# A change to a kernel

A Trainium2 kernel in Tile. Each change is traced through the code before it is run; then its result is given, and at the end why.

## The inputs

From the reference program:

~~~python
kernel_name = 'mk_gps_d1_gnn_r8_cf39e1'
~~~

The reference program's inputs, by name, type and shape:

~~~text
x: float32 [12500, 256]
src: int32 [200000]
dst: int32 [200000]
edge_weight: float32 [200000]
L0_gnn_W: float32 [256, 256]
L0_gnn_b: float32 [256]
L0_mix_Wqkv: float32 [1536, 256]
L0_mix_Wout: float32 [256, 512]
L0_mix_bout: float32 [256]
L0_ffn_gate_w: float32 [256, 8]
L0_ffn_gate_b: float32 [8]
L0_ffn_w1: float32 [8, 256, 1024]
L0_ffn_b1: float32 [8, 1024]
L0_ffn_w2: float32 [8, 1024, 256]
L0_ffn_b2: float32 [8, 256]
~~~

## The kernel

This version passes the check below. Parts that the changes do not touch are left out, as marked.

~~~python
from contextlib import ExitStack
import concourse.bass as bass
import concourse.tile as tile
from concourse import mybir
from concourse.bass import ds
from concourse._compat import with_exitstack
F32 = mybir.dt.float32
F32R = mybir.dt.float32r
BF = mybir.dt.bfloat16
I32 = mybir.dt.int32
AF = mybir.ActivationFunctionType
OP = mybir.AluOpType
AX = mybir.AxisListType
PSUM = bass.MemoryType.PSUM
DRAM = bass.MemoryType.DRAM
Off = bass.IndirectOffsetOnAxis
N, D, NE = 12500, 256, 200000
H, DH = 8, 64
E, F, CAP = 8, 1024, 1954
EPS = 1e-5
B = 118
NB = -(-N // B)
NL = N - (NB - 1) * B
NP = NB * B
NS = -(-NB // 4) * 4
EB = 125
# ... lines 27 to 36 left out
RW = 2 * D + 2
ES = 2048
JR = 256
NOJOB = E * ES
RBR = NOJOB + JR
NJ = (N + 8 * (JR - 1)) // JR + 1
HOT = 4096.0
BIG = 1.0e6
FMAX = 3.4028234663852886e38
MAGIC = 12582912.0
@with_exitstack
def gps_layer(ctx: ExitStack, tc: tile.TileContext, x, src, dst, ew, gW, gb, Wqkv, Wout, bout,
              gate_w, gate_b, w1, b1, w2, b2, out):
    nc = tc.nc
    V, S, G, T, SY = nc.vector, nc.scalar, nc.gpsimd, nc.tensor, nc.sync
    ctx.enter_context(tc.manual_schedule())
    cst = ctx.enter_context(tc.tile_pool(name="cst", bufs=1))
# ... lines 54 to 56 left out
    b1_d = dram.tile([E, 128, F // 128], F32, name="b1_d")
# ... lines 58 to 60 left out
    rb_d = dram.tile([RBR, RW], F32, name="rb_d")
    def bcast(ap, p, n, off=0):
        return bass.AP(tensor=ap.tensor, offset=ap.offset + off, ap=[[0, p], [1, n]])
    dif = cst.tile([128, 128], I32, name="dif")
    G.iota(dif, pattern=[[1, 128]], base=0, channel_multiplier=-1)
    ident = cst.tile([128, 128], F32, name="ident")
    V.tensor_scalar(ident, dif, 0.0, None, op0=OP.is_equal)
    identb = cst.tile([128, 128], BF, name="identb")
    V.tensor_copy(identb, ident)
    lows = cst.tile([128, 128], BF, name="lows")
    V.tensor_scalar(lows, dif, 0.0, None, op0=OP.is_gt)
    V.scalar_tensor_tensor(lows, identb, HOT, lows, op0=OP.mult, op1=OP.add)
    lowi = cst.tile([128, 128], BF, name="lowi")
    V.tensor_scalar(lowi, dif, 0.0, None, op0=OP.is_ge)
# ... lines 75 to 77 left out
    G.iota(iof, pattern=[[1, 128]], base=0, channel_multiplier=0, allow_small_or_imprecise_dtypes=True)
    io4 = cst.tile([128, 128, 4], BF, name="io4")
    V.tensor_copy(io4, iof[:, :, None].to_broadcast([128, 128, 4]))
    ut_i = cst.tile([128, CT, CT + 1], I32, name="ut_i")
    G.iota(ut_i, pattern=[[-1, CT], [1, CT + 1]], base=0, channel_multiplier=0)
    U = cst.tile([128, CT, CT + 1], BF, name="U")
    V.tensor_scalar(U, ut_i, 0.0, None, op0=OP.is_gt)
    brow = cst.tile([2, 2, D], F32, name="brow")
    for k, a in enumerate((gb, bout)):
# ... lines 87 to 92 left out
    V.tensor_copy(first, ident[:2, :1])
    V.tensor_tensor(brow[:, 1], brow[:, 0], bh, op=OP.subtract)
    V.tensor_tensor(brow[:, 0], bh, brow[:, 1], op=OP.subtract)
    V.scalar_tensor_tensor(bhl, brow[:, 0], first, brow[:, 1], op0=OP.mult, op1=OP.add)
    ones2 = cst.tile([2, 128], F32R, name="ones2")
    V.tensor_copy(ones2, onesb[:2])
# ... lines 99 to 102 left out
    def split(hi, lo, v):
        S.activation(hi, v, AF.Copy)
        V.tensor_tensor(lo, v, hi, op=OP.subtract)
    HL = ((0, 0), (0, 1), (1, 0))
    def mul3(p, lhs, rhs, first=True, last=True):
        for i, (h, k) in enumerate(HL):
            for c in range(2):
                T.matmul(p, lhs(h, c), rhs(k, c), start=(first and i == 0 and c == 0), stop=(last and i == 2 and c == 1))
    Mw = cst.tile([128, 2, 2, D], F32R, name="Mw")
    ga = ctx.enter_context(tc.tile_pool(name="ga", bufs=2))
    zr = ga.tile([128, 1024], F32, name="zr", bufs=1)
    G.memset(zr, 0.0)
    def zero_fill(v):
        v = v.rearrange("a b -> (a b)").rearrange("(p q) -> p q", p=128)
        per = v.shape[1]
        for q in range(0, per, 1024):
            n = min(per, q + 1024) - q
            SY.dma_start(v[:, q:q + n], zr[:, :n])
            yield
# ... lines 122 to 127 left out
    with tc.tile_pool(name="pw", bufs=2) as pw, tc.tile_pool(name="pwp", bufs=2, space=PSUM) as pwp:
# ... lines 129 to 134 left out
        V.tensor_copy(cent, ident)
        for h in range(2):
            hs = slice(h * 64, h * 64 + 64)
# ... lines 138 to 140 left out
        for a in range(2):
            p = pwp.tile([128, 2, 128], F32, name="p")
            for c in range(2):
                T.transpose(p[:, c, :], wg[:, a, c * 128:(c + 1) * 128], ident)
            split(WgT[:, 0, :, a * 128:(a + 1) * 128], WgT[:, 1, :, a * 128:(a + 1) * 128], p)
        for a in range(4):
            p = pwp.tile([128, 2, 128], F32, name="p")
            for c in range(2):
                T.transpose(p[:, c, :], wo[:, c, a * 128:(a + 1) * 128], ident)
            S.activation(WoT[:, a, :], p.rearrange("p a b -> p (a b)"), AF.Copy)
        for a in range(8):
            p = pwp.tile([128, 2, 128], F32, name="p")
            for c in range(2):
                T.matmul(p[:, c, :], wkv[:, a, c * 128:(c + 1) * 128], cent, start=True, stop=True)
            split(WkvT[:, 0, :, a * 128:(a + 1) * 128], WkvT[:, 1, :, a * 128:(a + 1) * 128], p)
        b1r = pw.tile([E * F // 128, 128], F32, name="b1r")
        SY.dma_start(b1r, b1.rearrange("e (f p) -> (e f) p", p=128))
        pb = pwp.tile([128, 2, 128], F32, name="p")
        T.transpose(pb[:, 0, :64], b1r, ident[:64, :64])
        b1t = pw.tile([128, E, F // 128], F32, name="b1t")
        S.activation(b1t.rearrange("p a b -> p (a b)"), pb[:, 0, :64], AF.Copy)
        SY.dma_start(b1_d.rearrange("e p f -> p e f"), b1t)
        b2r = pw.tile([E, D], F32, name="b2r")
        SY.dma_start(b2r, b2)
        b2h = pw.tile([E, 2, D], F32R, name="b2h")
        split(b2h[:, 0], b2h[:, 1], b2r)
# ... lines 167 to 173 left out
    with tc.tile_pool(name="ep0", bufs=1) as ep0:
        si = ep0.tile([EB, EC], I32, name="si")
        di = ep0.tile([EB, EC], I32, name="di")
# ... lines 177 to 181 left out
        V.tensor_scalar(sb, sf, 1.0 / B, -(B - 1) / (2 * B), op0=OP.mult, op1=OP.add)
        V.tensor_scalar(sb, sb, MAGIC, None, op0=OP.add)
        V.tensor_scalar(sb, sb, MAGIC, None, op0=OP.subtract)
        V.tensor_copy(sbh, sb)
        V.scalar_tensor_tensor(sf, sb, -float(B), sf, op0=OP.mult, op1=OP.add)
        V.tensor_copy(key, di)
        V.scalar_tensor_tensor(key, key, 128.0, sf, op0=OP.mult, op1=OP.add)
# ... lines 189 to 194 left out
    for k in range(2):
        G.iota(lbase[:, k:k + 1], pattern=[[1, 1]], base=0, channel_multiplier=2 * LROW[k],
               allow_small_or_imprecise_dtypes=True)
    scst = ecst.enter_context(ExitStack())
    so = scst.enter_context(tc.tile_pool(name="so", bufs=2))
# ... lines 200 to 203 left out
    def sort_one(c):
        cs = slice(c * CT, (c + 1) * CT)
        O[c] = so.tile([EB, 4, NS, 4], BF, name="O", bufs=5)
        V.tensor_tensor(O[c], io4[:EB, None, :NS].to_broadcast([EB, 4, NS, 4]), wide(sbh[:, cs], NS),
                        op=OP.is_equal)
    def sort_hot(c):
        k = int(c >= CH[0])
        pf = sps.tile([NS, CT + 1], F32, name="pq")
        for t in range(CT):
            T.matmul(pf, O[c][:, t // 4, :, t % 4], U[:EB, t, :], start=(t == 0), stop=(t == CT - 1))
        cc[c] = so.tile([NS, CT], BF, name="cc")
        S.activation(cc[c], pf[:, :CT], AF.Copy)
        oi[c] = so.tile([NS, 1], I32, name="oi", bufs=6)
        of = so.tile([NS, 1], F32, name="of")
        V.tensor_scalar(of, cnt[:, 0:1], float(LCAP[k]), 2.0, op0=OP.min, op1=OP.mult)
# ... lines 219 to 227 left out
    def sort_count(c):
        cb[c] = so.tile([EB, 4, NS, 4], BF, name="cb")
        for g in range(4):
            pc = sps.tile([EB, 4, NS], F32, name="pc")
            T.matmul(pc, lows[:EB, :EB], O[c][:, g].rearrange("p s t -> p t s"), start=True, stop=False)
            for t in range(4):
                T.matmul(pc[:, t, :], cc[c][:, 4 * g + t:4 * g + t + 1].to_broadcast([NS, EB]),
                         identb[:NS, :NS], start=False, stop=(t == 3))
            S.activation(cb[c][:, g].rearrange("p s t -> p t s"), pc, AF.Relu, bias=nhot[:EB])
    def sort_rank(c):
        cs = slice(c * CT, (c + 1) * CT)
        f2 = so.tile([EB, 4, NS // 2, 4], BF, name="f2")
        V.tensor_tensor(f2, cb[c][:, :, :NS // 2], cb.pop(c)[:, :, NS // 2:], op=OP.add)
        f4 = so.tile([EB, 4, NS // 4, 4], BF, name="f4")
        V.tensor_tensor(f4, f2[:, :, :NS // 4], f2[:, :, NS // 4:], op=OP.add)
        rk = so.tile([EB, CT], BF, name="rk")
        with nc.allow_low_precision("one term of the sum is not zero"):
            V.tensor_reduce(rk.rearrange("p (g t) -> p g t", t=4), f4.rearrange("p g s t -> p g t s"),
                            axis=AX.X, op=OP.add)
        R = so.tile([EB, 4, RC, 4], BF, name="R")
        V.tensor_tensor(R, io4[:EB, None, :RC].to_broadcast([EB, 4, RC, 4]), wide(rk, RC), op=OP.is_equal)
        Rm[c] = so.tile([EB, 4, 4, RC, 2], F32, name="Rm", bufs=3)
        Rv = R.rearrange("p g r t -> p g t r")
        for k, m in ((0, key), (1, wv)):
            V.tensor_tensor(Rm[c][:, :, :, :, k], Rv,
                            m[:, cs].rearrange("p (g t) -> p g t", t=4)[:, :, :, None].to_broadcast([EB, 4, 4, RC]),
                            op=OP.mult)
    def sort_wide(c):
        Of[c] = so.tile([EB, 4, 4, NS], F32, name="Of")
        S.activation(Of[c].rearrange("p g t s -> p g s t"), O.pop(c), AF.Copy)
    def sort_place(c):
        pm = sps.tile([NS, RC, 2], F32, name="pq")
        for t in range(CT):
            T.matmul(pm, Of[c][:, t // 4, t % 4, :], Rm[c][:, t // 4, t % 4], start=(t == 0), stop=(t == CT - 1))
        ms = so.tile([NS, RC, 2], F32, name="ms", bufs=3)
        S.activation(ms, pm, AF.Copy)
        return ms
    def sort_store(c, ms):
        G.indirect_dma_start(out=L_d[int(c >= CH[0])][:, :], out_offset=Off(ap=oi.pop(c)[:, :1], axis=1),
                             in_=ms.rearrange("p a b -> p (a b)"), in_offset=None)
    def sort_gen():
        pf, ms = {}, {}
        for i in range(NCH + 5):
            if 0 <= i - 5 < NCH:
                sort_store(i - 5, ms.pop(i - 5))
            if i < NCH:
                sort_one(i)
            if 0 <= i - 1 < NCH:
                sort_sum(i - 1, pf.pop(i - 1))
# ... lines 277 to 279 left out
            yield max(0, i - 4)
# ... lines 281 to 286 left out
            yield max(0, i - 4)
    sg = sort_gen()
    with tc.tile_pool(name="zp", bufs=2) as zp, tc.tile_pool(name="zps", bufs=2, space=PSUM) as zps:
        xg, mv, rs, xn, zs, pt, px = {}, {}, {}, {}, {}, {}, {}
# ... lines 291 to 300 left out
        def z_stats(g):
# ... lines 302 to 311 left out
            S.activation(rs[g][:, 0, :nb], mv[g][:, :nb, 1], AF.Sqrt, bias=epsc[:B])
        def z_norm(g):
            nb = min(4, NB - g)
            r = rs.pop(g)
            V.reciprocal(r[:, 0, :nb], r[:, 0, :nb])
            V.scalar_tensor_tensor(r[:, 1, :nb], mv.pop(g)[:, :nb, 0], -1.0, r[:, 0, :nb], op0=OP.mult, op1=OP.mult)
            xn[g] = zp.tile([B, 4, D], F32, name="xn")
            for b in range(nb):
                S.activation(xn[g][:, b], xg[g][:, b], AF.Identity, bias=r[:, 1, b:b + 1], scale=r[:, 0, b:b + 1])
            xg.pop(g)
            zs[g] = zp.tile([B, 4, D], F32, name="zs")
        def z_turn(b):
            p = zps.tile([128, 2, B], F32, name="pt")
            for c in range(2):
                T.transpose(p[:, c, :], xn[b // 4 * 4][:, b % 4, c * 128:(c + 1) * 128], ident[:B, :B])
            pt[b] = zp.tile([128, 2, 2, B], F32R, name="xt", bufs=5)
            S.activation(pt[b][:, 0], p, AF.Copy)
            px[b] = p
        def z_low(b):
            V.tensor_tensor(pt[b][:, 1], px.pop(b), pt[b][:, 0], op=OP.subtract)
            SY.dma_start(xt_d[b], pt[b].rearrange("p h a b -> p (h a b)").bitcast(F32))
        def z_mul(b):
            g, j = b // 4 * 4, b % 4
            pz = zps.tile([B, D], F32, name="pz")
            t = pt.pop(b)
            mul3(pz, lambda h, c: t[:, h, c, :], lambda h, c: WgT[:, h, c, :])
            S.activation(zs[g][:, j], pz, AF.Copy)
            if b == NB - 1 or j == 3:
                nb = min(4, NB - g)
                SY.dma_start(z_d[g * B:(g + nb) * B].rearrange("(b p) d -> p b d", p=B), zs[g][:, :nb])
        def z_gen():
            z_load(0)
            z_load(4)
            for i in range(NB + 9):
                if i % 4 == 0 and i < NB:
                    z_stats(i)
                if i % 4 == 2 and 0 <= i - 2 < NB:
                    z_norm(i - 2)
                if 0 <= i - 8 < NB:
                    z_mul(i - 8)
                if 0 <= i - 6 < NB:
                    z_low(i - 6)
                if 0 <= i - 5 < NB:
                    z_turn(i - 5)
                yield
# ... lines 357 to 362 stand in the diff
            pass
    at = wcst.enter_context(tc.tile_pool(name="at", bufs=2, side="right"))
    aps = ctx.enter_context(tc.tile_pool(name="aps", bufs=1, space=PSUM))
    ml, gt, sel, acc, old = {}, {}, {}, {}, {}
    LEAD = 10
    now = dict(P=0.0, E=0.0, V=0.0, A=0.0)
    def spend(cost):
        for k, c in zip("EVA", cost):
            if c:
                now[k] = max(now[k], now["P"]) + c
    def fits(cost):
        return all(now[k] <= now["P"] + 1500 for k, c in zip("EVA", cost) if c)
    class Stream:
        def __init__(self, gen):
            self.gen, self.cost, self.done = gen, (0, 0, 0), False
        def step(self):
            c = next(self.gen, "end")
            if c == "end":
                self.done = True
                return False
            if c is None:
                return False
            spend(c)
            return True
    def lists(k, q):
        tb = TB[k]
        ng = min(GB, NB - q * GB)
        mt = ml[k, "mt", q] = ga.tile([128, GB, tb, 2], F32, name="mt", padded_shape=[128, GB, max(TB), 2])
        lv = bass.AP(tensor=L_d[k].tensor, offset=L_d[k].offset + q * GB * LROW[k] * 2,
                     ap=[[2 * tb, 128], [2 * LROW[k], ng], [1, 2 * tb]])
        SY.dma_start(mt[:, :ng].rearrange("p a b c -> p a (b c)"), lv)
        ki = ga.tile([128, GB, tb], I32, name="ki", padded_shape=[128, GB, max(TB)])
        V.tensor_copy(ki[:, :ng], mt[:, :ng, :, 0])
        ds_ = ml[k, "dst", q] = ga.tile([128, GB, tb], I32, name="dsti", padded_shape=[128, GB, max(TB)])
        V.tensor_scalar(ds_[:, :ng], ki[:, :ng], 7, None, op0=OP.logical_shift_right)
        V.tensor_scalar(ki[:, :ng], ki[:, :ng], 127, None, op0=OP.bitwise_and)
        sl = ml[k, "sl", q] = ga.tile([128, GB, tb], F32, name="sl", padded_shape=[128, GB, max(TB)])
        V.tensor_copy(sl[:, :ng], ki[:, :ng])
    def fetch(k, i):
        b, t = divmod(i, TB[k])
        q, j = divmod(b, GB)
        gt[i] = ga.tile([128, D], F32, name="g", bufs=LEAD + 2)
        G.indirect_dma_start(out=gt[i], out_offset=None, in_=z_d[:, :],
                             in_offset=Off(ap=ml[k, "dst", q][:, j, t:t + 1], axis=0))
        now["P"] = max(now["P"], now["E"] - 8000, now["V"] - 8000) + 1045
    def select(k, i):
        b, t = divmod(i, TB[k])
        q, j = divmod(b, GB)
        sel[i] = ga.tile([128, B], F32, name="s1", bufs=5)
        V.tensor_scalar(sel[i], iof[:, :B], ml[k, "sl", q][:, j, t:t + 1], ml[k, "mt", q][:, j, t, 1:2],
                        op0=OP.is_equal, op1=OP.mult)
# ... lines 414 to 424 left out
    def keep(b):
        e = ga.tile([B, D], F32, name="new", bufs=3)
        V.tensor_tensor(e, acc.pop(b), old.pop(b), op=OP.add)
        SY.dma_start(e1_d[b * B:(b + 1) * B], e)
        spend((0, 340, 0))
    def gather(k, pool, nacc, beside):
# ... lines 431 to 439 left out
        for i in range(nt):
            q, r = divmod(i, GB * tb)
# ... lines 442 to 447 left out
            b, t = divmod(i, tb)
            if t == 0:
                if b + 2 < NB:
                    load_old(k, b + 2)
                acc[b] = pool.tile([B, D], F32, name="acc", bufs=nacc)
            T.matmul(acc[b], sel.pop(i), gt.pop(i), start=(t == 0), stop=(t == tb - 1))
# ... lines 454 to 461 left out
    def attn_gen():
        dots = aps.tile([128, 4, 128], F32, name="dots")
        xt, sq, kv, ss = {}, {}, {}, {}
        def load(b):
            xt[b] = at.tile([128, 2, 2, B], F32R, name="axt", bufs=4)
            SY.dma_start(xt[b].rearrange("p h a b -> p (h a b)").bitcast(F32), xt_d[b])
        def half(b, u):
            if u == 0:
                kv[b] = at.tile([B, 2, 512], F32, name="kv", bufs=3)
                sq[b] = at.tile([B, 16, DH], F32, name="sq")
            p = aps.tile([B, 512], F32, name="kvp", bufs=2)
            mul3(p, lambda h, c: xt[b][:, h, c, :], lambda h, c: WkvT[:, h, c, u * 512:(u + 1) * 512])
            S.activation(sq[b][:, u * 8:u * 8 + 8, :].rearrange("p a b -> p (a b)"), p, AF.Square)
            S.activation(kv[b][:, u], p, AF.Copy)
        def var(b):
            ss[b] = at.tile([B, 16], F32, name="ss")
            V.tensor_reduce(ss[b], sq.pop(b), axis=AX.X, op=OP.add)
            V.tensor_scalar(ss[b], ss[b], 1.0 / DH, EPS, op0=OP.mult, op1=OP.add)
            V.tensor_tensor(ss[b][:, :8], ss[b][:, :8], ss[b][:, 8:], op=OP.mult)
            S.activation(ss[b][:, :8], ss[b][:, :8], AF.Sqrt)
        def scale(b):
            s = ss.pop(b)
            V.reciprocal(s[:, :8], s[:, :8])
            v = kv[b][:, 1].rearrange("p (a b) -> p a b", a=8)
            V.tensor_tensor(v, v, s[:, :8, None].to_broadcast([B, 8, DH]), op=OP.mult)
        def dot(b, hh):
            for h in hh:
                hs = slice(h * 128, h * 128 + 128)
                T.matmul(dots[:, h, :], kv[b][:, 0, hs], kv[b][:, 1, hs], start=(b == 0 and h == 0),
                         stop=(b == NB - 1 and h == 3), skip_group_check=True)
        load(0)
        load(1)
        for i in range(NB + 2):
            if i + 2 < NB:
                load(i + 2)
            if i < NB:
                half(i, 0)
            yield (1330, 0, 1050)
            if 0 <= i - 1 < NB:
                var(i - 1)
            yield (0, 1300, 100)
            if 0 <= i - 2 < NB:
                dot(i - 2, (0, 1))
            yield (440, 0, 0)
            if i < NB:
                half(i, 1)
            yield (1330, 0, 1050)
            if 0 <= i - 1 < NB:
                scale(i - 1)
            yield (0, 650, 0)
            if 0 <= i - 2 < NB:
                dot(i - 2, (2, 3))
            yield (440, 0, 0)
        db = at.tile([128, 4, 128], F32, name="db", bufs=1)
        V.memset(db, 0.0)
        for u in range(2):
            us = slice(u * 64, u * 64 + 64)
            S.activation(db[us, :, us], dots[us, :, us], AF.Copy, scale=1.0 / N)
        Tt = at.tile([128, 4, D], F32, name="Tt", bufs=1)
        yield (0, 0, 0)
        for h in range(4):
            p = aps.tile([128, D], F32, name="kvp", bufs=2)
            T.matmul(p, db[:, h, :], Wq[:, h, :], start=True, stop=True)
            S.activation(Tt[:, h, :], p, AF.Copy)
            yield (440, 0, 0)
        for c in range(2):
            p = aps.tile([128, D], F32, name="kvp", bufs=2)
            for h in range(4):
                T.matmul(p, Tt[:, h, c * 128:(c + 1) * 128], WoT[:, h, :], start=(h == 0), stop=(h == 3))
            split(Mw[:, 0, c, :], Mw[:, 1, c, :], p)
            yield (1750, 300, 300)
# ... lines 533 to 536 left out
    def beside_first(i, n):
        if i % 4 == 0:
            next(zrg, None)
        while sdone[0] < left * (i + 1) / n:
            sdone[0] += 1
            next(sg, None)
            spend((1600, 1300, 3400) if sdone[0] % 2 else (3400, 3700, 200))
        while not ag.done and fits((1, 1, 1)):
            if not ag.step():
                break
    gather(0, aps, 1, beside_first)
# ... lines 548 to 551 left out
    V.tensor_scalar(ov[:, 0:1], cnt[:, 1:2], float(RC), None, op0=OP.is_gt)
    for k in range(2):
        V.tensor_scalar(ov[:, k + 1:k + 2], cnt[:, 2 + k:3 + k], float(LCAP[k]), None, op0=OP.is_gt)
    po = sps.tile([3, NS], F32, name="pq")
    T.matmul(po, ov, ident[:NS, :NS], start=True, stop=True)
    o1 = so.tile([3, 1], F32, name="o1")
    V.tensor_reduce(o1, po, axis=AX.X, op=OP.max)
    po2 = sps.tile([1, 3], F32, name="pq")
    T.matmul(po2, o1, ident[:3, :3], start=True, stop=True)
    o2 = so.tile([1, 1], F32, name="o2")
    V.tensor_reduce(o2, po2, axis=AX.X, op=OP.max)
    bad = cst.tile([1, 1], I32, name="bad")
# ... lines 564 to 566 left out
    with tc.If(badv > 0):
        with tc.tile_pool(name="fb", bufs=1) as fb, tc.tile_pool(name="fbp", bufs=1, space=PSUM) as fbp:
            for _ in zero_fill(L_d[1]):
                pass
            SY.dma_start(e1_d[:N], x)
            with tc.For_i(0, EC) as i:
                s_i = fb.tile([EB, 1], I32, name="s_i")
                d_i = fb.tile([EB, 1], I32, name="d_i")
# ... lines 575 to 578 left out
                G.indirect_dma_start(out=m, out_offset=None, in_=z_d[:, :], in_offset=Off(ap=d_i[:, :1], axis=0))
                V.tensor_scalar(m, m, w_i, None, op0=OP.mult)
# ... lines 581 to 583 left out
                T.matmul(pe, s_f.to_broadcast([EB, EB]), ident[:EB, :EB], start=True, stop=True)
                eq = fb.tile([EB, EB], F32, name="eq")
                V.tensor_scalar(eq, pe, s_f, None, op0=OP.is_equal)
                pq = fbp.tile([EB, D], F32, name="pq")
                T.matmul(pq, eq, m, start=True, stop=True)
                low = fb.tile([EB, EB], F32, name="low")
                V.tensor_scalar(low, dif[:EB, :EB], 0.0, None, op0=OP.is_lt)
                V.tensor_tensor(low, low, eq, op=OP.mult)
                du = fb.tile([EB, 1], F32, name="du")
                V.tensor_reduce(du, low, axis=AX.X, op=OP.add)
                V.tensor_scalar(du, du, BIG, None, op0=OP.mult)
                w_x = fb.tile([EB, 1], I32, name="w_x")
                V.tensor_tensor(w_x, du, s_f, op=OP.add)
                cur = fb.tile([EB, D], F32, name="cur")
                G.indirect_dma_start(out=cur, out_offset=None, in_=e1_d[:, :], in_offset=Off(ap=s_i[:, :1], axis=0))
                V.tensor_add(cur, cur, pq)
                G.indirect_dma_start(out=e1_d[:, :], out_offset=Off(ap=w_x[:, :1], axis=0), in_=cur, in_offset=None,
                                     bounds_check=N - 1, oob_is_err=False)
    rp = ctx.enter_context(tc.tile_pool(name="rp", bufs=2))
    cps = ctx.enter_context(tc.tile_pool(name="cps", bufs=1, space=PSUM))
# ... lines 604 to 608 left out
    V.tensor_scalar(rev, iof[:, :E], -1.0, float(E), op0=OP.mult, op1=OP.add)
    lim = rp.tile([128, E], F32, name="lim", bufs=1)
    V.tensor_scalar(lim, iof[:, :E], float(ES), float(CAP), op0=OP.mult, op1=OP.add)
    base = rp.tile([128, E], F32, name="base", bufs=1)
    V.tensor_scalar(base, iof[:, :E], float(ES), -1.0, op0=OP.mult, op1=OP.add)
    tok = rp.tile([128, 1], F32, name="tok", bufs=1)
    G.iota(tok, pattern=[[1, 1]], base=1, channel_multiplier=1, allow_small_or_imprecise_dtypes=True)
    there = rp.tile([128, 1], F32, name="there", bufs=1)
    V.tensor_scalar(there, tok, float(NL), None, op0=OP.is_le)
    RG = 4
    NG = -(-NB // RG)
    A = {}
# ... lines 621 to 624 left out
        return a[:, :, None].to_broadcast([B, RG, E])
    def bce(a):
        return a[:B, None, :].to_broadcast([B, RG, E])
    def nr(q):
        return min(RG, NB - q * RG)
    def load_row(b):
        A["xt", b] = rp.tile([128, 2, 2, B], F32R, name="xt", bufs=3)
        SY.dma_start(A["xt", b].rearrange("p h a b -> p (h a b)").bitcast(F32), xt_d[b])
        A["e", b] = rp.tile([B, D], F32, name="e", bufs=3)
        SY.dma_start(A["e", b], e1_d[b * B:(b + 1) * B])
    def mix(b):
        py = A["py", b] = cps.tile([B, D], F32, name="py")
        xt = A.pop(("xt", b))
        mul3(py, lambda h, c: xt[:, h, c, :], lambda h, c: Mw[:, h, c, :], last=False)
        T.matmul(py, ones2[:, :B], bhl, start=False, stop=True)
    def stat(b):
        q, j = divmod(b, RG)
        if j == 0:
            A["row", q] = rp.tile([B, RG, RW], F32, name="row", bufs=3)
            A["mv", q] = rp.tile([B, RG, 2], F32, name="rmv", bufs=3)
        row = A["row", q]
        V.tensor_tensor(row[:, j, D:2 * D], A.pop(("py", b)), A.pop(("e", b)), op=OP.add)
        st = rp.tile([B, 6], F32, name="rst")
        V.bn_stats(st, row[:, j, D:2 * D])
        V.bn_aggr(A["mv", q][:, j], st)
        if j == nr(q) - 1:
            n = nr(q)
            A["rs", q] = rp.tile([B, RG], F32, name="rrs")
            S.activation(A["rs", q][:, :n], A["mv", q][:, :n, 1], AF.Sqrt, bias=epsc[:B])
            if q == NG - 1:
                n -= 1
                SY.dma_start(out[(NB - 1) * B:], row[:NL, n, D:2 * D])
            SY.dma_start(out[q * RG * B:(q * RG + n) * B].rearrange("(b p) d -> p b d", p=B), row[:, :n, D:2 * D])
    def norm(q):
        rs, mv, row = A.pop(("rs", q)), A.pop(("mv", q)), A["row", q]
        n = nr(q)
        V.reciprocal(rs[:, :n], rs[:, :n])
        for j in range(n):
# ... lines 663 to 669 stand in the diff
        S.activation(A["lt", q, j], p, AF.Copy)
    def logit(q, j):
        if j == 0:
            A["pl", q] = cps.tile([B, RG + 1, E], F32, name="pl")
        lt = A.pop(("lt", q, j))
        for c in range(2):
            T.matmul(A["pl", q][:, j], lt[:, c, :], gwt[:, c, :], start=(c == 0), stop=(c == 1))
    def soft(q):
        lg = A["lg", q] = rp.tile([B, RG, E], F32, name="lg", bufs=3)
        n = nr(q)
        if n < RG:
            V.memset(lg, 0.0)
        V.tensor_tensor(lg[:, :n], A.pop(("pl", q))[:, :n], bce(gbt)[:, :n], op=OP.add)
        mx = rp.tile([B, RG], F32, name="mx")
        V.tensor_reduce(mx, lg, axis=AX.X, op=OP.max)
        V.tensor_tensor(lg, lg, bc(mx), op=OP.subtract)
        S.activation(lg, lg, AF.Exp)
    def pick(q):
        lg, row = A.pop(("lg", q)), A["row", q]
        pr = row[:, :, 2 * D]
        sm = rp.tile([B, RG], F32, name="sm")
        t3 = rp.tile([B, RG, E], F32, name="t3")
        V.tensor_reduce(sm, lg, axis=AX.X, op=OP.add)
        V.reciprocal(sm, sm)
        V.tensor_tensor(lg, lg, bc(sm), op=OP.mult)
        V.tensor_reduce(pr, lg, axis=AX.X, op=OP.max)
        V.tensor_tensor(t3, lg, bc(pr), op=OP.is_equal)
        V.tensor_tensor(t3, t3, bce(rev), op=OP.mult)
        V.tensor_reduce(sm, t3, axis=AX.X, op=OP.max)
        oh = A["oh", q] = rp.tile([B, RG, E], F32, name="oh", bufs=3)
        V.tensor_tensor(oh, bce(rev), bc(sm), op=OP.is_equal)
        if q == NG - 1:
            n = nr(q)
            V.tensor_scalar(oh[:, n - 1], oh[:, n - 1], there[:B], None, op0=OP.mult)
            if n < RG:
                V.memset(oh[:, n:], 0.0)
        ohb = A["ohb", q] = rp.tile([B, 2 * RG + 1, E], BF, name="ohb")
        V.memset(ohb, 0.0)
        V.tensor_copy(ohb[:, RG:2 * RG], oh)
    def place(q):
        ohb = A.pop(("ohb", q))
        pp = A["pp", q] = cps.tile([B, RG + 1, E], F32, name="pl")
        T.matmul(pp, lowi[:B, :B], ohb[:, RG:], start=True, stop=False)
        for d in range(1, RG + 1):
            T.matmul(pp, onesb[:B, :B], ohb[:, RG - d:2 * RG + 1 - d], start=False, stop=(d == RG))
    def slot(q):
        pp, oh, row = A.pop(("pp", q)), A.pop(("oh", q)), A["row", q]
# ... lines 717 to 719 left out
        V.tensor_tensor(t3, pp[:, :RG], bce(base), op=OP.add)
        V.tensor_tensor(base[:B], base[:B], pp[:, RG], op=OP.add)
        V.tensor_tensor(t3, t3, oh, op=OP.mult)
        V.tensor_reduce(s, t3, axis=AX.X, op=OP.add)
        V.tensor_tensor(t3, oh, bce(lim), op=OP.mult)
        V.tensor_reduce(e_, t3, axis=AX.X, op=OP.add)
        V.tensor_tensor(e_, s, e_, op=OP.is_ge)
        si = A["si", q] = rp.tile([B, RG], I32, name="rsi", bufs=3)
        V.scalar_tensor_tensor(si, e_, BIG, s, op0=OP.mult, op1=OP.add)
        for j in range(RG):
            V.tensor_scalar(row[:, j, 2 * D + 1:2 * D + 2], tok[:B], float((q * RG + j) * B), None, op0=OP.add)
    def send(q, j):
        G.indirect_dma_start(out=rb_d[:, :], out_offset=Off(ap=A["si", q][:, j:j + 1], axis=0),
                             in_=A["row", q][:, j], in_offset=None, bounds_check=NOJOB - 1, oob_is_err=False)
        now["P"] += 1045
        if j == nr(q) - 1:
            del A["si", q], A["row", q]
            snap[q] = rp.tile([1, E], F32, name="snap")
            V.tensor_copy(snap[q], base[:1])
            sent[0] = q + 1
    def route_gen():
        for b in range(2):
            while kept[0] <= b:
                yield None
            load_row(b)
            yield (0, 0, 0)
        for i in range(NG + 2):
            for j in range(RG):
                b = i * RG + j
                if b < NB:
                    if b + 2 < NB:
                        while kept[0] <= b + 2:
                            yield None
                        load_row(b + 2)
                    mix(b)
                    yield (780, 0, 0)
                if 0 <= i - 1 < NG:
                    q = i - 1
# ... lines 758 to 769 stand in the diff
                if 0 <= i - 2 < NG and j == 0:
                    pick(i - 2)
                    yield (0, 1000, 0)
            if 0 <= i - 1 < NG:
                soft(i - 1)
                yield (0, 300, 100)
            if 0 <= i - 2 < NG:
                place(i - 2)
                yield (200, 0, 0)
                slot(i - 2)
                yield (0, 900, 0)
                for j in range(nr(i - 2)):
                    yield (0, 0, 0)
                    send(i - 2, j)
                yield (0, 0, 0)
    W = 4
    done = rp.tile([1, E], F32, name="done", bufs=1)
    V.memset(done, 0.0)
    incl = rp.tile([1, E, E], F32, name="incl", bufs=1)
    V.tensor_tensor(incl, iof[:1, :E, None].to_broadcast([1, E, E]), iof[:1, None, :E].to_broadcast([1, E, E]),
                    op=OP.is_ge)
    est = rp.tile([1, E], F32, name="est", bufs=1)
    V.tensor_scalar(est, iof[:1, :E], float(ES), -1.0, op0=OP.mult, op1=OP.add)
    def choose(counts, n, last):
        def t(name, *sh):
            return rp.tile([1, *sh], F32, name=name)
        av, pr, cm, ej, tj, dj = t("av", E), t("pr", E), t("cm", W, E), t("ej", W), t("tj", W), t("dj", W)
        x3 = t("x3", E, E)
        w3 = t("w3", W, E)
        V.tensor_tensor(av, counts, est, op=OP.subtract)
        V.tensor_scalar(av, av, float(CAP), float(JR - 1) if last else 0.0, op0=OP.min, op1=OP.add)
        V.tensor_scalar(av, av, 1.0 / JR, -(JR - 1) / (2.0 * JR), op0=OP.mult, op1=OP.add)
        V.tensor_scalar(av, av, MAGIC, None, op0=OP.add)
        V.scalar_tensor_tensor(av, av, MAGIC, done, op0=OP.subtract, op1=OP.subtract)
        V.tensor_tensor(x3, incl, av[:, None, :].to_broadcast([1, E, E]), op=OP.mult)
        V.tensor_reduce(pr, x3, axis=AX.X, op=OP.add)
        jj = iof[:1, :W]
        V.tensor_tensor(cm, pr[:, None, :].to_broadcast([1, W, E]), jj[:, :, None].to_broadcast([1, W, E]), op=OP.is_le)
        V.tensor_reduce(ej, cm, axis=AX.X, op=OP.add)
        V.tensor_tensor(w3, cm, pr[:, None, :].to_broadcast([1, W, E]), op=OP.mult)
        V.tensor_reduce(tj, w3, axis=AX.X, op=OP.max)
        V.tensor_tensor(w3, ej[:, :, None].to_broadcast([1, W, E]), iof[:1, None, :E].to_broadcast([1, W, E]), op=OP.is_equal)
        V.tensor_tensor(w3, w3, done[:, None, :].to_broadcast([1, W, E]), op=OP.mult)
        V.tensor_reduce(dj, w3, axis=AX.X, op=OP.add)
        V.tensor_tensor(dj, dj, tj, op=OP.subtract)
        V.tensor_tensor(dj, dj, jj, op=OP.add)
        job = rp.tile([1, 2, W], I32, name="job", bufs=3)
        V.tensor_scalar(tj, ej, float(ES), None, op0=OP.mult)
        V.scalar_tensor_tensor(tj, dj, float(JR), tj, op0=OP.mult, op1=OP.add)
        V.tensor_scalar(job[:, 0], tj, float(NOJOB), None, op0=OP.min)
        V.tensor_scalar(job[:, 1], ej, float(E - 1), None, op0=OP.min)
        V.tensor_tensor(pr, pr, av, op=OP.subtract)
        V.tensor_scalar(pr, pr, -1.0, float(n), op0=OP.mult, op1=OP.add)
        V.tensor_scalar(pr, pr, 0.0, None, op0=OP.max)
        V.tensor_tensor(pr, pr, av, op=OP.min)
        V.tensor_tensor(done, done, pr, op=OP.add)
        spend((0, 2200, 0))
        return job
    JB = {}
    fx = {}
    def job_load(n, job, k):
# ... lines 831 to 920 stand in the diff
                w = min(W, NJ - got)
                if q < NG and got + w > (q * RG * B - 8 * (JR - 1)) // JR:
                    return False
                wave = choose(snap[q - 1], w, q == NG)
                got += w
            job_load(n, wave, n % W)
            return True
# ... lines 928 to 963 stand in the diff
        while n < limit and fits((1, 1, 1)):
            n += 1
            if not ag.done:
                if ag.step():
                    continue
                if ag.done:
                    wcst.close()
# ... lines 971 to 978 stand in the diff
        kept[0] = max(0, (i - 1) // tb)
        work(4)
    gather(1, cps, 2, beside_second)
    kept[0] = NB
    while not (rg.done and jg.done):
        now["P"] += 1045
        work(4)
_INS = ["x", "src", "dst", "edge_weight", "L0_gnn_W", "L0_gnn_b", "L0_mix_Wqkv", "L0_mix_Wout", "L0_mix_bout",
        "L0_ffn_gate_w", "L0_ffn_gate_b", "L0_ffn_w1", "L0_ffn_b1", "L0_ffn_w2", "L0_ffn_b2"]
def kernel(**inputs):
    import numpy as np
    import concourse.bacc as bacc
    from concourse.bass_utils import run_bass_kernel_spmd
    nc = bacc.Bacc("TRN2", target_bir_lowering=False, num_devices=1)
    arrays, args = {}, []
    for name in _INS:
        a = np.ascontiguousarray(inputs[name])
        arrays[f"in_{name}_dram"] = a
        args.append(nc.dram_tensor(f"in_{name}_dram", a.shape, mybir.dt.from_np(a.dtype), kind="ExternalInput").ap())
    args.append(nc.dram_tensor("out_0_dram", (N, D), F32, kind="ExternalOutput").ap())
    with tile.TileContext(nc) as tc:
        gps_layer(tc, *args)
    r = run_bass_kernel_spmd(nc, [arrays], core_ids=[0])
    return r.results[0]["out_0_dram"]
~~~

## The check

Each version is built for the chip and then run in the instruction-level simulator with its race detector on. The run must end, and the outputs must be finite and agree with the reference within bounds. A version can fail by a data race, a semaphore race, a deadlock, NaN or inf, wrong values, a read of memory that it has not written, or a refusal by the build. The simulator fills memory that was never written with NaN and refuses most reads of bytes that still belong to an earlier tile. Tile gives a tile its slot at its first write; tiles of one tag take their slots in the order in which the code first writes them, while other ready work may be reordered; a deadlock over slots is found when the kernel is built.

## Change 1, to the kernel above

~~~diff
--- before.py
+++ after.py
@@ -357,6 +357,7 @@
         zg = z_gen()
         for k in sg:
             next(zg, None)
+            next(zg, None)
             if k == CH[0]:
                 break
         for _ in zg:
@@ -663,7 +664,7 @@
             V.tensor_scalar(row[:, j, :D], row[:, j, D:2 * D], mv[:, j, 0:1], rs[:, j:j + 1],
                             op0=OP.subtract, op1=OP.mult)
     def turn(q, j):
-        p = aps.tile([128, 2, B], F32, name="dots")
+        p = cps.tile([128, 2, B], F32, name="py")
         for c in range(2):
             T.transpose(p[:, c, :], A["row", q][:, j, c * 128:(c + 1) * 128], ident[:B, :B])
         A["lt", q, j] = rp.tile([128, 2, B], F32, name="lt", bufs=3)
@@ -758,12 +759,12 @@
                     if j == 0:
                         norm(q)
                         yield (0, 1350, 0)
-                    if j < nr(q):
-                        turn(q, j)
-                        yield (250, 0, 280)
                 if b < NB:
                     stat(b)
                     yield (0, 800, 20)
+                if 0 <= i - 1 < NG and j < nr(i - 1):
+                    turn(i - 1, j)
+                    yield (250, 0, 280)
                 if 0 <= i - 1 < NG and j < nr(i - 1):
                     logit(i - 1, j)
                     yield (120, 0, 0)
@@ -831,90 +832,108 @@
         rv = nc.sync.value_load(job[0:1, 0, k:k + 1], min_val=0, max_val=NOJOB)
         ev = nc.sync.value_load(job[0:1, 1, k:k + 1], min_val=0, max_val=E - 1)
         xp = fx["pool"]
-        rt = xp.tile([128, 2, RW], F32, name="rt", bufs=3)
+        rt = xp.tile([128, 2, RW], F32, name="rt", bufs=4)
         SY.dma_start(rt, rb_d[ds(rv, JR)].rearrange("(a p) c -> p a c", p=128))
-        w1s = xp.tile([128, 2, F], F32, name="w1s", bufs=1)
+        w1s = xp.tile([128, 2, F], F32, name="w1s")
         SY.dma_start(w1s, w1[ds(ev, 1)].rearrange("e (a p) f -> p (e a) f", p=128))
-        w2s = xp.tile([128, 8, D], F32, name="w2s", bufs=1)
+        w2s = xp.tile([128, 8, D], F32, name="w2s")
         SY.dma_start(w2s, w2[ds(ev, 1)].rearrange("e (a p) d -> p (e a) d", p=128))
         b1t = xp.tile([128, 8], F32, name="b1t", bufs=3)
         SY.dma_start(b1t, b1_d[ds(ev, 1)].rearrange("e p f -> p (e f)"))
         b2t = xp.tile([2, D], F32R, name="b2t", bufs=3)
         SY.dma_start(b2t.bitcast(F32), b2_d[ds(ev, 1)].rearrange("e h d -> (e h) d"))
         JB[n] = dict(rt=rt, w1s=w1s, w2s=w2s, b1=b1t, b2=b2t)
-    def job_w1(n, c):
+    def w1_part(n, p, lo):
         j = JB[n]
-        if c == 0:
+        if p == 0 and not lo:
             j["w1"] = fx["pool"].tile([128, 2, 2, F], F32R, name="w1h", bufs=1)
-        split(j["w1"][:, 0, c], j["w1"][:, 1, c], j["w1s"][:, c])
-    def job_w2(n, c):
+        f = slice(p * 256, p * 256 + 256)
+        half(lo, j["w1"][:, 0, :, f], j["w1"][:, 1, :, f], j["w1s"][:, :, f])
+    def w2_part(n, p, lo):
         j = JB[n]
-        if c == 0:
+        if p == 0 and not lo:
             j["w2"] = fx["pool"].tile([128, 2, 8, D], F32R, name="w2h", bufs=1)
-        f = slice(4 * c, 4 * c + 4)
-        split(j["w2"][:, 0, f], j["w2"][:, 1, f], j["w2s"][:, f])
-    def job_turn(n, i):
+        f = slice(2 * p, 2 * p + 2)
+        half(lo, j["w2"][:, 0, f], j["w2"][:, 1, f], j["w2s"][:, f])
+    def half(lo, h, l, v):
+        if lo:
+            V.tensor_tensor(l, v, h, op=OP.subtract)
+        else:
+            S.activation(h, v, AF.Copy)
+    def job_turn(n):
         j = JB[n]
-        if i == 0:
-            j["x"] = fx["pool"].tile([128, 2, 2, JR], F32R, name="xe")
-        p = aps.tile([128, 2, 128], F32, name="dots")
-        for c in range(2):
-            T.transpose(p[:, c, :], j["rt"][:, i, c * 128:(c + 1) * 128], ident)
-        ts_ = slice(i * 128, i * 128 + 128)
-        split(j["x"][:, 0, :, ts_], j["x"][:, 1, :, ts_], p)
-    def job_up(n, f2):
+        j["x"] = fx["pool"].tile([128, 2, 2, 2, 128], F32R, name="xe")
+        p = j["px"] = aps.tile([128, 2, 2, 128], F32, name="dots")
+        for i in range(2):
+            for c in range(2):
+                T.transpose(p[:, c, i, :], j["rt"][:, i, c * 128:(c + 1) * 128], ident)
+    def x_part(n, lo):
+        j = JB[n]
+        half(lo, j["x"][:, 0], j["x"][:, 1], j["px"])
+    def job_up(n, p):
+        j = JB[n]
+        if p == 0:
+            j["h"] = fx["pool"].tile([128, 2, 8, JR], F32R, name="hT", bufs=1)
+        j["ph", p] = ph = aps.tile([128, 2, JR], F32, name="kvp", bufs=2)
+        for u in range(2):
+            f = 2 * p + u
+            mul3(ph[:, u], lambda h, c: j["w1"][:, h, c, f * 128:(f + 1) * 128],
+                 lambda h, c: j["x"][:, h, c].rearrange("p i r -> p (i r)"))
+    def h_part(n, p, lo):
+        j = JB[n]
+        fs = slice(2 * p, 2 * p + 2)
+        if not lo:
+            hf = j["hf", p] = fx["pool"].tile([128, 2, JR], F32, name="hf")
+            for u in range(2):
+                S.activation(hf[:, u], j["ph", p][:, u], AF.Relu, bias=j["b1"][:, 2 * p + u:2 * p + u + 1])
+        half(lo, j["h"][:, 0, fs], j["h"][:, 1, fs], j["hf", p])
+    def job_down(n, p):
+        j = JB[n]
+        if p == 0:
+            j["py"] = aps.tile([128, 2, D], F32, name="acc")
+        for i in range(2):
+            if p == 0:
+                T.matmul(j["py"][:, i], ones2, j["b2"], start=(i == 0), stop=False, skip_group_check=True)
+            for f in (2 * p, 2 * p + 1):
+                for h, w in HL:
+                    T.matmul(j["py"][:, i], j["h"][:, h, f, i * 128:i * 128 + 128], j["w2"][:, w, f, :], start=False,
+                             stop=(p == 3 and i == 1 and f == 7 and (h, w) == HL[-1]), skip_group_check=True)
+    def y_part(n):
+        j = JB[n]
+        j["y"] = fx["pool"].tile([128, 2, D], F32, name="y")
+        for i in range(2):
+            S.activation(j["y"][:, i], j["py"][:, i], AF.Copy, scale=j["rt"][:, i, 2 * D:2 * D + 1])
+    def job_out(n, i):
         j = JB[n]
         xp = fx["pool"]
-        if f2 == 0:
-            j["h"] = xp.tile([128, 2, 8, JR], F32R, name="hT", bufs=1)
-        ph = aps.tile([128, 2, JR], F32, name="kvp", bufs=2)
-        hf = xp.tile([128, 2, JR], F32, name="hf")
-        for u in range(2):
-            f = 2 * f2 + u
-            mul3(ph[:, u], lambda h, c: j["w1"][:, h, c, f * 128:(f + 1) * 128], lambda h, c: j["x"][:, h, c, :])
-            S.activation(hf[:, u], ph[:, u], AF.Relu, bias=j["b1"][:, f:f + 1])
-        fs = slice(2 * f2, 2 * f2 + 2)
-        split(j["h"][:, 0, fs], j["h"][:, 1, fs], hf)
-    def job_down(n, i):
+        y, rt = j["y"][:, i], j["rt"][:, i]
+        if i == 0:
+            j["u"] = xp.tile([128, 2, D], F32, name="u")
+            j["tj"] = xp.tile([128, 2], I32, name="tj")
+            ti = xp.tile([128, 2], F32, name="ti")
+            V.tensor_scalar(ti, j["rt"][:, :, 2 * D + 1], 0.0, BIG, op0=OP.is_equal, op1=OP.mult)
+            V.scalar_tensor_tensor(j["tj"], j["rt"][:, :, 2 * D + 1], -1.0, ti, op0=OP.add, op1=OP.add)
+        u = j["u"][:, i]
+        V.tensor_scalar(u, y, FMAX, 1.0e4, op0=OP.is_gt, op1=OP.mult)
+        v = xp.tile([128, D], F32, name="v")
+        V.tensor_scalar(v, y, -FMAX, -1.0e4, op0=OP.is_lt, op1=OP.mult)
+        fin = xp.tile([128, D], I32, name="fin")
+        V.tensor_scalar(fin, y, 0.0, 0.0, op0=OP.mult, op1=OP.is_equal)
+        V.tensor_tensor(u, u, v, op=OP.add)
+        V.copy_predicated(u, fin, y)
+        V.tensor_tensor(u, u, rt[:, D:2 * D], op=OP.add)
+    def job_put(n, i):
         j = JB[n]
-        py = aps.tile([128, D], F32, name="acc")
-        for f in range(8):
-            for k, (h, w) in enumerate(HL):
-                T.matmul(py, j["h"][:, h, f, i * 128:i * 128 + 128], j["w2"][:, w, f, :],
-                         start=(f == 0 and k == 0), stop=False)
-        T.matmul(py, ones2, j["b2"], start=False, stop=True)
-        if i == 0:
-            j["y"] = fx["pool"].tile([128, 2, D], F32, name="y")
-        S.activation(j["y"][:, i], py, AF.Copy, scale=j["rt"][:, i, 2 * D:2 * D + 1])
-    def job_out(n):
-        j = JB[n]
-        xp = fx["pool"]
-        y, rt = j["y"], j["rt"]
-        u = xp.tile([128, 2, D], F32, name="u")
-        V.tensor_scalar(u, y, FMAX, 1.0e4, op0=OP.is_gt, op1=OP.mult)
-        v = xp.tile([128, 2, D], F32, name="v")
-        V.tensor_scalar(v, y, -FMAX, -1.0e4, op0=OP.is_lt, op1=OP.mult)
-        V.tensor_tensor(u, u, v, op=OP.add)
-        fin = xp.tile([128, 2, D], I32, name="v")
-        V.tensor_scalar(fin, y, 0.0, 0.0, op0=OP.mult, op1=OP.is_equal)
-        V.copy_predicated(u, fin, y)
-        V.tensor_tensor(u, u, rt[:, :, D:2 * D], op=OP.add)
-        ti = xp.tile([128, 2], F32, name="ti")
-        V.tensor_scalar(ti, rt[:, :, 2 * D + 1], 0.0, BIG, op0=OP.is_equal, op1=OP.mult)
-        tj = xp.tile([128, 2], I32, name="tj")
-        V.scalar_tensor_tensor(tj, rt[:, :, 2 * D + 1], -1.0, ti, op0=OP.add, op1=OP.add)
-        j["u"], j["tj"] = u, tj
-    def job_put(n):
-        j = JB.pop(n)
-        for i in range(2):
-            G.indirect_dma_start(out=out, out_offset=Off(ap=j["tj"][:, i:i + 1], axis=0), in_=j["u"][:, i], in_offset=None,
-                                 bounds_check=N - 1, oob_is_err=False)
-            now["P"] += 1045
+        G.indirect_dma_start(out=out, out_offset=Off(ap=j["tj"][:, i:i + 1], axis=0), in_=j["u"][:, i], in_offset=None,
+                             bounds_check=N - 1, oob_is_err=False)
+        now["P"] += 1045
+        if i:
+            del JB[n]
     def job_gen():
         got, wave = 0, None
         def load(n):
             nonlocal got, wave
-            if n >= NJ:
+            if n >= NJ or n in JB or n < 0:
                 return True
             if n == got:
                 q = sent[0]
@@ -928,36 +947,50 @@
         while not load(0):
             yield None
         yield (0, 0, 0)
-        for n in range(NJ + 1):
-            if n < NJ:
-                if n == 0:
-                    for c in range(2):
-                        job_w1(0, c)
-                        yield (0, 2200, 1800)
-                for i in range(2):
-                    job_turn(n, i)
-                    yield (250, 340, 280)
-                for c in range(2):
-                    job_w2(n, c)
-                    yield (0, 2200, 1800)
-                for f2 in range(4):
-                    job_up(n, f2)
-                    yield (1330, 600, 1200)
-                    if f2 == 0 and n:
-                        job_put(n - 1)
+        is_job = lambda n: 0 <= n < NJ
+        for t in range(-8, 8 * NJ + 18):
+            n, s = divmod(t, 8)
+            if is_job(n):
+                if s < 4:
+                    job_up(n, s)
+                else:
+                    job_down(n, s - 4)
+            if s == 5 and is_job(n + 1):
+                job_turn(n + 1)
+            m, r = divmod(t - 1, 8)
+            if r < 4 and is_job(m):
+                w2_part(m, r, True)
+            if r >= 4 and is_job(m + 1):
+                w1_part(m + 1, r - 4, True)
+            if s == 7 and is_job(n + 1):
+                x_part(n + 1, True)
+            m, r = divmod(t - 2, 8)
+            if r < 4 and is_job(m):
+                h_part(m, r, True)
+            if s in (4, 7) and is_job(n - 1):
+                job_out(n - 1, int(s == 7))
+            if s in (1, 3) and is_job(n - 2):
+                job_put(n - 2, int(s == 3))
+            yield (1400, 1300, 0)
+            if s < 4 and is_job(n):
+                w2_part(n, s, False)
+            if s >= 4 and is_job(n + 1):
+                w1_part(n + 1, s - 4, False)
+            if s == 6 and is_job(n + 1):
+                x_part(n + 1, False)
+            m, r = divmod(t - 1, 8)
+            if r < 4 and is_job(m):
+                h_part(m, r, False)
+            if s == 0 and is_job(n - 1):
+                y_part(n - 1)
+            if s >= 5:
+                load(n + 2)
+            if s < 3:
+                load(n + 1)
+            if s == 3:
                 while not load(n + 1):
                     yield None
-                yield (0, 0, 0)
-                for i in range(2):
-                    job_down(n, i)
-                    yield (2750, 0, 360)
-                    if n + 1 < NJ:
-                        job_w1(n + 1, i)
-                        yield (0, 2200, 1800)
-                job_out(n)
-                yield (0, 3000, 0)
-            else:
-                job_put(n - 1)
+            yield (0, 0, 1350)
     rg, jg = Stream(route_gen()), Stream(job_gen())
     def work(limit):
         n = 0
@@ -971,8 +1004,9 @@
                     fx["stack"] = ctx.enter_context(ExitStack())
                     fx["pool"] = fx["stack"].enter_context(tc.tile_pool(name="xp", bufs=2, side="right"))
                 continue
-            if rg.step() or jg.step():
-                continue
+            p = rg.step()
+            if fits((1, 1, 1)):
+                p = jg.step() or p
             return
     def beside_second(i, n):
         tb = TB[1]
~~~

### Trace

1. The diff, in order.
 - The z loop calls `next(zg, None)` twice per sort step.
 - `turn` moves from `aps` tag `dots` to `cps` tag `py`. In `route_gen` it is now emitted after `stat`.
 - `job_load`: `rt` goes from 3 to 4 buffers, and `w1s`, `w2s` from 1 to 2.
 - `w1_part`, `w2_part`, `x_part` and `h_part` split the hi (ScalarE) and lo (VectorE) halves. `xe` becomes [128,2,2,2,128], and `dots` holds [128,2,2,128].
 - `job_down` keeps both halves in one `acc` tile [128,2,D]. `y_part`, `job_out` and `job_put` work per half, and `fin` gets its own tag.
 - `load` skips loaded jobs. `job_gen` is a modulo pipeline of 8 steps per job. Once the attention stream is done, `work` makes one step of `rg` and perhaps one of `jg`, and returns.

2. Z loop. Does the faster pace break a lifetime? The z tiles live in `zp` and `zps`, the sort tiles in `so` and `sps`. The order inside each generator is unchanged. `for _ in zg: pass` drains what remains, and an exhausted `next(zg, None)` returns None. No lifetime or dependency crosses between the two streams.

3. `turn` on `py` (one buffer). Trip i=1, j=0, b=4: `mix(4)` writes `py`; `norm(0)`; `stat(4)` reads it by `A.pop(("py", b))`; then `turn(0,0)` takes the slot, and `S.activation(A["lt", q, j], p, AF.Copy)` empties it; `logit`; then `mix(5)`. Every reader of the old tile is emitted before the next writer. At i=27, `mix` is absent and `turn` runs for j<nr(26)=2. Size: 2·118·4 = 944 bytes, inside one 2 KiB bank. The row is normalised at j==0, before `turn`. The slot order closes.

4. PSUM count. `aps`: `dots` 1, `kvp` 2, `acc` 1. `cps`: `py` 1, `pl` 1, `acc` 2. That is eight banks. The new `dots` tile is 2·2·128·4 = 2048 bytes and the new `acc` is 2·256·4 = 2048, each exactly one bank. The count does not change.

5. Job constants: NJ = 14540//256+1 = 57; t runs from -8 to 473. First trips: job 0 is loaded before the loop, so at n=-1 `load(0)` returns True.
 - t=-4: `w1_part(0,0,False)` allocates `w1h`.
 - t=-3: `job_turn(0)`, w1 lo 0, hi 1, and a try at `load(1)`.
 - t=-2: lo 1, hi 2, x hi.
 - t=-1: lo 2, x lo, hi 3.
 - t=0: `job_up(0,0)` reads columns 0–255 (part 0, lo at t=-3) and x (lo at t=-1).
 - t=0 then emits w1 lo 3, which `job_up(0,3)` needs at t=3.
 Every read follows its write.

6. Does `job_down` read halves that exist? `h_part(0,p)` is hi at t=p+1 and lo at t=p+2; w2 part p is hi at t=p and lo at p+1. `job_down(0,p)` is at t=p+4 and reads h rows 2p, 2p+1 and w2 rows 2p, 2p+1. For p=3, h lo is emitted at t=5 and w2 lo at t=4, both before t=7. Closed.

7. Single-buffer reuse.
 - `w1h` of job 1 is first written at t=4, after `job_up(0,3)` at t=3.
 - `w2h` of job 1 is first written at t=8, after `job_down(0,3)` at t=7.
 - `hT` of job 1 is first written at t=9, though its `tile()` call is at t=8.
 - `acc` of job 1 is first written at t=12, and `y_part(0)` reads the old one at t=8.
 - `dots` is written at t=5 of each period and last read at t=7.
 - `kvp`: `job_up(0,2)` at t=2 needs `h_part(0,0,False)`, emitted at t=1.
 No slot waits on a reader emitted later, so no cycle over slots appears.

8. Loads ahead. `load(n+2)` starts at s=5 of job n.
 - `w1s` (2): job n's last read is at 8n, before 8n+5.
 - `w2s` (2): last read 8n+4, before 8n+5.
 - `rt` (4): last read by `job_out(n,1)` at 8n+15; job n+4 loads at 8n+21 at the earliest.
 - `b1t`, `b2t` (3): last reads at 8n+4; reuse at 8n+13.
 - `u`, `tj` (2): the put ends at 8n+19; reuse at 8n+28.
 - `y` and `hf` have wider margins.
 The blocking `load(n+1)` at s=3 keeps loads in sequence, so `n == got` and the `wave` order hold. `del JB[n]` comes after the last use, and `load` never asks for an older job.

9. Accumulation in `acc`. The first matmul has `start=(i == 0)` on `py[:,0]`; the bias matmul on `py[:,1]` has start False. Does it add to stale data? The Trainium skill's PSUM page says `first_mm` clears the bits of the whole bank over the written quadrants, and that a matmul without it overwrites where the bit is clear. M=128 covers all four quadrants. The columns are disjoint, so the second half overwrites and later parts add. `skip_group_check=True` stands on every one of these matmuls, and no other matmul enters the bank before `y_part`.

10. Shapes. The `x` slice rearranges (i r) to 256 columns, matching `ph[:, u]`; `px` is laid out as c, i, 128, like `x[:,0]`. `w1[:, 0, :, f]` and `w1s[:, :, f]` are both [128,2,256]. VectorE has at most one PSUM input (`px`). GpSimd touches none: `job_put` sends `u` from SBUF. In `job_out`, `fin` is computed before the add and from `y`, so its value does not change; `tj` is made at i==0, t=12, before the put at t=17.

11. `work`. The `return` is now unconditional after one step of `rg` and perhaps one of `jg`. Can it stop progress? The final loop adds 1045 to `now["P"]` until both are done, so `fits` becomes true again. `kept[0] = NB` frees `rg`, then `sent` reaches NG and `load` succeeds. Last job 56: `job_out` at t=460 and 463, puts at 465 and 467, inside the range.

12. DRAM order. `rt` loads still wait for the `sent` condition, and the out scatters come from rows whose `stat` store was emitted earlier; Tile orders these accesses by its tracking.

13. Space. Growth in `xp` is 4112 + 8192 + 8192 bytes, about 20 KiB; `v` halves and `fin` takes what it freed. `xp` comes to about 123 KiB. `rp`'s printed large tiles add about 35 KiB, and `ga`'s known ones add over 20 KiB. The rest of `cst`, `ga` and `rp` is partly left out, so the total cannot be formed.

14. Forecast. No fault follows from the printed lines. The riskiest new access is the second half of `acc`, started without its own first flag; `start=(i == 0)` on the same bank closes it. The remaining doubt is SBUF space, where a refusal would come first.

Verdict before the run: it passes the check (chance of passing: 79 in 100).

### Result

The version passed the check.

## Why change 1 passed

A near version deadlocked:

~~~text
DeadlockException: Deadlock detected!
Tile dots_27871 (needed by I-27872, InstMatmult from kernel.py::669) is waiting for a slot of tag 'dots' (without tag= or offset=, a tile's tag is its name) of pool 'aps' (bufs=1); all of that tag's slots are held by dots_27783.
Tile g_27903 (needed by I-27906, InstDMACopy from kernel.py::406) is waiting for a slot of tag 'g' (without tag= or offset=, a tile's tag is its name) of pool 'ga' (bufs=12); all of that tag's slots are held by g_27719, g_27728, g_27735, g_27754, g_27768, g_27789, g_27799, g_27837, g_27857, g_27864, g_27876, g_27892.
[cut]
~~~

From that version to this one:

~~~diff
--- before.py
+++ after.py
@@ -665,5 +665,5 @@
                             op0=OP.subtract, op1=OP.mult)
     def turn(q, j):
-        p = aps.tile([128, 2, B], F32, name="dots")
+        p = cps.tile([128, 2, B], F32, name="py")
         for c in range(2):
             T.transpose(p[:, c, :], A["row", q][:, j, c * 128:(c + 1) * 128], ident[:B, :B])
@@ -760,10 +760,10 @@
                         norm(q)
                         yield (0, 1350, 0)
-                    if j < nr(q):
-                        turn(q, j)
-                        yield (250, 0, 280)
                 if b < NB:
                     stat(b)
                     yield (0, 800, 20)
+                if 0 <= i - 1 < NG and j < nr(i - 1):
+                    turn(i - 1, j)
+                    yield (250, 0, 280)
                 if 0 <= i - 1 < NG and j < nr(i - 1):
                     logit(i - 1, j)
~~~

`job_gen` now holds `dots` across yields: `job_turn` fills `j["px"]` at s=5, `x_part` reads it at s=6 and again at s=7. Once the attention stream is done, `work` runs `rg.step()` before `jg.step()` in each call, so route steps land inside that hold.

In the near version `turn` also took `aps` tag `dots` (bufs=1). The message names that request: `dots_27871` is needed by an InstMatmult at `kernel.py::669`, which is the `T.transpose` in `turn`. It waits for `dots_27783`, likely a job's `px`. The transpose then waits for readers emitted later, while those readers likely queue behind work that needs the stalled TensorE, such as `turn`'s own `S.activation`. The `g` wait, with 12 slots held, likely follows because the gather matmuls sit behind the same transpose.

`p = cps.tile([128, 2, B], F32, name="py")` removes the shared slot. Only route code uses `py`, and `turn` now comes after `stat(b)`, so `mix`'s tile has its reader emitted first. With `turn` still ahead of `stat`, `py` would be asked for while `mix` held it (not run).

In the kernel before the change `job_turn` ran `split` at once, with no yield between fill and last read. The message shows the slot still held; that a tile gives its slot back only after all its readers is Tile's release rule.

On a chip. No chip run of this version is shown, and a pass in the simulator leaves that open.

The trace in hindsight. Step 3 decided it: every reader of a `py` tile is emitted before its next writer. Step 7 closed `dots` only within the job stream and did not set its hold, s=5 to s=7, beside route steps. The danger behind the move to `py` therefore went unnamed, and step 14's "riskiest new access" looked at `acc` instead.

Step 8, "`y` and `hf` have wider margins": false. `hf` part p (p = 0 or 1) is last read at 8n+p+2 and its slot reused at 8n+p+3, one step; for parts 2 and 3 it is five steps. `y` is last read at 8n+15 and reused at 8n+24, nine steps, the same as `u` (8n+19 to 8n+28). Both orders still hold.

Step 2 rested on partly left-out lines, step 13 on an unformed total. The pass settles the SBUF space doubt for the build.

To carry over. When a change spreads the fill and the last read of a single-buffer tile over several yields, check whether another interleaved generator takes the same pool tag between them. If that other use moves to a new tag, check that the tag's earlier reader is emitted before it.
